# A change to a kernel

A Trainium2 kernel in Tile for eight cores. Each change is traced through the code before it is run; then its result is given, and at the end why.

## The inputs

From the reference program:

~~~python
kernel_name = 'mk_sandwich_d1_jaxref_r4_2019e7'
~~~

The reference program's inputs, by name, type and shape, before any split over the cores:

~~~text
L0_attn_x: bfloat16 [4, 1024, 512]
L0_attn_w_qkv: bfloat16 [1536, 512]
L0_attn_b_qkv: bfloat16 [1536]
L0_attn_w_out: bfloat16 [512, 512]
L0_attn_b_out: bfloat16 [512]
L0_ffn_router_weight: bfloat16 [8, 512]
L0_ffn_gate_up_proj: bfloat16 [8, 704, 512]
L0_ffn_down_proj: bfloat16 [8, 512, 352]
L0_ffn_sh_gate_w: bfloat16 [1408, 512]
L0_ffn_sh_up_w: bfloat16 [1408, 512]
L0_ffn_sh_down_w: bfloat16 [512, 1408]
L0_ffn_shared_gate_w: bfloat16 [1, 512]
~~~

## The kernel

This version passes the check below. Parts that the changes do not touch are left out, as marked.

~~~python
import math
import ml_dtypes
import numpy as np
from concourse import bass, mybir
from concourse.libnrt import PhysicalAddress, get_dma_mask_from_physical, logical_to_physical_core_id
ALL = ("core_a", "core_b", "hbm")
BF = mybir.dt.bfloat16
HF = mybir.dt.float16
F32 = mybir.dt.float32
U32 = mybir.dt.uint32
I32 = mybir.dt.int32
ACT = mybir.ActivationFunctionType
ALU = mybir.AluOpType
AX = mybir.AxisListType
RG = [list(range(8))]
EPS = 1e-5
CAP = 160
NQ = 8 * CAP // 128
NO = 7
ROW = 514
FAR = 1 << 20
def input_shard_spec():
    return {
        "L0_attn_x": (("core_a", "core_b"), "hbm", None),
        "L0_ffn_gate_up_proj": (ALL, None, None),
        "L0_ffn_down_proj": (ALL, None, None),
        "L0_ffn_sh_gate_w": (ALL, None),
        "L0_ffn_sh_up_w": (ALL, None),
        "L0_ffn_sh_down_w": (ALL, None),
    }
def _consts():
# ... lines 32 to 59 left out
    iota8 = np.tile(np.arange(8.0), (128, 1))
    e = np.arange(8)
    tri = np.tile(((e[None, :] < e[:, None]) * 128.0).reshape(1, 64), (128, 1))
    thr = np.tile(CAP + np.arange(4) * 128.0, (128, 1))
    jv = np.tile(np.arange(8.0) * 128.0, (128, 1))
    first = np.tile(np.arange(8.0) * 128.0, (128, 1))
    mid = np.tile(896.0 - 96.0 * np.arange(8.0), (128, 1))
    late = np.tile(224.0 - 32.0 * np.arange(8.0), (128, 1))
# ... lines 68 to 73 left out
def kernel(tc, ins, outs):
    nc = tc.nc
    PE = mybir.EngineType.PE
# ... lines 77 to 84 left out
    hS = nc.dram_tensor("hS", [(NQ + NO) * 128, ROW], HF)
    yD = nc.dram_tensor("yD", [1024, 512], BF)
# ... lines 87 to 90 left out
    ):
        att_cm = tc.sbuf_pool(name="att", bufs=1)
        att = att_cm.__enter__()
        pid = nc.vector.partition_id()
        def psum(shape, dt, name):
            return ps.tile(shape, dt, tag="ps", name=name)
        def psum2(shape, dt, name):
            return ps.tile(shape, dt, tag="sc", name=name)
        order = tc.manual_schedule()
        order.__enter__()
        xs = per.tile([128, 4, 512], BF, tag="xs", name="xs")
# ... lines 102 to 105 left out
        hfc = per.tile([128, 2944], HF, name="hfc_s")
        nc.sync.dma_start(out=hfc[:, 0:128], in_=hfc_d[:, 0:128])
        b12 = att.tile([12, 128], BF, name="b12")
        nc.scalar.dma_start(out=b12[:], in_=ins["L0_attn_b_qkv"][:].rearrange("(a b) -> a b", a=12))
        bfc = per.tile([128, 128], BF, name="bfc_s")
        nc.scalar.dma_start(out=bfc[:], in_=bfc_d[:, :])
        wqkv = per.tile([128, 4, 1536], BF, tag="wqkv", name="wqkv")
# ... lines 113 to 115 left out
        vbias = att.tile([128, 512], BF, name="vbias")
        nc.sync.dma_start(out=vbias[:], in_=ins["L0_attn_b_qkv"][1024:1536].unsqueeze(0).broadcast_to([128, 512]))
        fc = per.tile([128, 512 + 16 + 8 + 8 + 64 + 4 + 8 + 8 + 8 + 8], F32, name="fc_s")
        nc.sync.dma_start(out=fc[:], in_=fc_d[:, :])
        m_gu = att.tile([128, 4, 2, 176], BF, name="m_gu")
        nc.sync.dma_start_transpose(out=m_gu[:, :, 0, :], in_=ins["L0_ffn_sh_gate_w"][:, :])
        nc.sync.dma_start_transpose(out=m_gu[:, :, 1, :], in_=ins["L0_ffn_sh_up_w"][:, :])
        m_egu = att.tile([128, 4, 704], BF, name="m_egu")
        nc.sync.dma_start_transpose(out=m_egu[:], in_=ins["L0_ffn_gate_up_proj"][0, :, :])
        nc.sync.dma_start(out=hfc[:, 896:2944], in_=hfc_d[:, 896:2944])
        m_sd = per.tile([128, 11, 64], BF, name="m_sd")
        nc.sync.dma_start_transpose(out=m_sd[:], in_=ins["L0_ffn_sh_down_w"][:, :])
        wout = att.tile([128, 4, 512], BF, name="wout")
        nc.sync.dma_start_transpose(out=wout[:], in_=ins["L0_attn_w_out"][:, :])
        nc.sync.dma_start(out=hfc[:, 128:896], in_=hfc_d[:, 128:896])
        ednat = att.tile([128, 4, 352], BF, name="ednat")
# ... lines 132 to 134 left out
        rwn = att.tile([9, 512], BF, name="rwn")
        nc.sync.dma_start(out=rwn[0:8, :], in_=ins["L0_ffn_router_weight"][:, :])
        nc.sync.dma_start(out=rwn[8:9, :], in_=ins["L0_ffn_shared_gate_w"][:, :])
        obias = att.tile([1, 512], BF, name="obias")
        nc.sync.dma_start(out=obias[:], in_=ins["L0_attn_b_out"][:].rearrange("(a b) -> a b", a=1))
        pairt = per.tile([128, 8], U32, name="pairt")
        nc.sync.dma_start(out=pairt[:], in_=pair_d[:, :])
        initt = att.tile([128, ROW // 2], U32, name="initt")
        nc.sync.dma_start(out=initt[:], in_=init_d[:, :])
        nc.sync.dma_start(
            out=hS[:, :].rearrange("(j p) r -> p j r", p=128),
            in_=initt[:].bitcast(HF).unsqueeze(1).broadcast_to([128, NQ + NO, ROW]),
        )
        ident = hfc[:, 0:128]
# ... lines 149 to 154 left out
        oddt = fc[:, 528:536]
        iota8 = fc[:, 536:544]
        tri = fc[:, 544:608].rearrange("p (a b) -> p a b", a=8)
        thr = fc[:, 608:612]
        jv = fc[:, 612:620]
        first = fc[:, 620:628]
        late = fc[:, 628:636]
        mid = fc[:, 636:644]
        neghalf = per.tile([128, 4], F32, name="neghalf")
        nc.gpsimd.memset(neghalf[:], -0.5)
        ones = per.tile([1, 128], BF, name="ones")
        nc.gpsimd.memset(ones[:], 1.0)
        bd = att.tile([128, 4, 4, 128], HF, name="bd")
        nc.gpsimd.memset(bd[:], 0.0)
        sloc = att.tile([128, 5, 128], F32, name="sloc")
        nc.gpsimd.memset(sloc[:, 0, :], 0.0)
        nc.scalar.activation(sloc[:, 4, 0:1], sloc[:, 0, 0:1], ACT.Silu)
        warm = psum([128, 512], F32, "warm")
        for _ in range(10):
            nc.tensor.matmul(warm[:], bd[:, 0, 0, :], bd[:, 0].rearrange("p g f -> p (g f)"), start=True, stop=True)
        a_gu = per.tile([128, 8, 8, 176], BF, name="a_gu")
        a_egu = per.tile([128, 8, 4, 704], BF, name="a_egu")
        a_ed = per.tile([128, 8, 3, 512], BF, name="a_ed")
        a_st = per.tile([128, 8, 128], HF, name="a_st")
        m_st = per.tile([128, 128], HF, name="m_st")
        def rstd_of(var, rstd, k):
            ve = wk.tile([128, k], F32, tag=f"ve{k}", name="ve")
            nc.vector.tensor_scalar_add(ve[:], var, EPS)
            nc.gpsimd.tensor_tensor(out=rstd, in0=ve[:], in1=neghalf[:, 0:k], op=ALU.pow)
        def stats(src, mv):
            st = wk.tile([128, 6], F32, tag="st", name="st", bufs=4)
            nc.vector.bn_stats(out=st[:], in_=src)
            nc.vector.bn_aggr(out=mv, in_=st[:])
        u = per.tile([128, 4, 512], HF, name="u")
        sh2 = per.tile([128, 4], F32, name="sh2")
        hT = per.tile([128, 4, 512], HF, name="hT")
        rw_s = per.tile([128, 4, 16], BF, name="rw_s")
        gate = per.tile([128, 512], BF, name="gate")
        w12 = per.tile([128, 2, 4], F32, name="w12")
        posu = per.tile([128, 2, 4], U32, name="posu")
        ej = per.tile([1, 16], I32, name="ej")
        if True:
            zk = att.tile([128, 2 * 4 * ROW], HF, tag="zk", name="zk")
            zT = zk[:, 0:2048].rearrange("p (a b) -> p a b", a=4)
            kd = zk[:, 2048:4096].rearrange("p (a b) -> p a b", a=4)
            mv1 = att.tile([128, 4, 2], F32, name="mv1")
            rs1 = att.tile([128, 4], F32, name="rs1")
            zs = []
            def znorm(t):
                z = wk.tile([128, 512], HF, tag="z", name="z", bufs=4)
                nc.vector.tensor_scalar(
                    out=z[:], in0=xs[:, t, :], scalar1=mv1[:, t, 0:1], scalar2=rs1[:, t : t + 1],
                    op0=ALU.subtract, op1=ALU.mult,
                )
                zs.append(z)
# ... lines 210 to 217 left out
            cc_cm = tc.collective(
                replica_groups=RG,
                shared_outs=[a_gu[:], a_egu[:], a_st[:], m_gu[:], m_egu[:], m_sd[:]],
                sems=3,
            )
            cc = cc_cm.__enter__()
            sems = cc.sems
            def bcast(k, dst, src, pattern, cc=cc, sems=sems):
                inc = cc.remote_dma_broadcast_einops(dst, src, remote_sem=sems[k], repeat=pattern)
                cc.wait_inc(sems[k], inc, acquire=[dst])
            bt = psum2([128, 12], BF, "bt")
            nc.tensor.transpose(bt[:], b12[:], bfc[0:12, 0:12])
            bcol = att.tile([128, 12], F32, name="bcol")
            nc.scalar.copy(bcol[:], bt[:])
            for t in range(4):
                tp = psum([128, 4, 128], HF, "tp")
                for hc in range(4):
                    nc.tensor.transpose(tp[:, hc, :], zs[t][:, hc * 128 : hc * 128 + 128], ident)
                if t < 3:
                    nc.scalar.copy(zT[:, :, t * 128 : t * 128 + 128], tp[:])
                else:
                    nc.vector.tensor_copy(zT[:, :, t * 128 : t * 128 + 128], tp[:])
            qT = att.tile([128, 4, 512], HF, name="qT")
            qdT = att.tile([128, 4, 512], HF, name="qdT")
            kT = att.tile([128, 4, 512], HF, name="kT")
            vv = att.tile([128, 4, 512], HF, name="vv")
            for g in range(4):
                pk = psum2([128, 512], F32, "pk")
                for hc in range(4):
                    nc.tensor.matmul(
# ... lines 248 to 250 left out
            def vproj(t):
                pv = psum([128, 512], F32, "pv")
                for hc in range(4):
                    nc.tensor.matmul(
                        pv[:], zT[:, hc, t * 128 : t * 128 + 128], wqkv[:, hc, 1024:1536], start=hc == 0, stop=hc == 3
                    )
                nc.vector.tensor_tensor(out=vv[:, t, :], in0=pv[:], in1=vbias[:], op=ALU.add)
            def kdecay(n):
                tk = psum2([128, 16, 32], HF, "tk")
                for g in range(4):
                    nc.tensor.transpose(
                        tk[:, 4 * g : 4 * g + 4, :].rearrange("p a b -> p (a b)"), kT[:, g, n * 128 : n * 128 + 128], ident
                    )
                nc.vector.tensor_tensor(
                    out=kd[:, n, :].rearrange("p (h d) -> p h d", h=16),
                    in0=tk[:],
                    in1=kdec.unsqueeze(2).broadcast_to([128, 16, 32]),
                    op=ALU.mult,
                )
            def qproj(g, half):
                ts = slice(half * 256, half * 256 + 256)
                pq = psum([128, 256], F32, "pq")
                for hc in range(4):
                    nc.tensor.matmul(
                        pq[:], wqkv[:, hc, g * 128 : g * 128 + 128], zT[:, hc, ts], start=hc == 0, stop=hc == 3
                    )
                nc.scalar.activation(qT[:, g, ts], pq[:], ACT.Identity, bias=bcol[:, g : g + 1])
            def qdecay(half):
                ts = slice(half * 256, half * 256 + 256)
                for g in range(4):
                    nc.vector.tensor_tensor(
                        out=qdT[:, g, ts].rearrange("p (n c) -> p n c", n=2),
                        in0=qT[:, g, ts].rearrange("p (n c) -> p n c", n=2),
                        in1=qdec[:, g : g + 1, :].broadcast_to([128, 2, 128]),
                        op=ALU.mult,
                    )
            par = att.tile([128, 1], F32, name="par")
            nc.vector.tensor_copy(par[:], oddt[:, bass.ds(pid, 1)])
            lamp = att.tile([128, 512], HF, name="lamp")
# ... lines 290 to 296 left out
            qproj(1, 0)
            up = psum2([128, 4, 4, 32], F32, "up")
            for n in range(4):
                for h in range(16):
                    hs = slice(h * 32, h * 32 + 32)
                    j = h % 4
                    nc.tensor.matmul(
                        up[32 * j : 32 * j + 32, n, h // 4, :], kd[:, n, hs], vv[:, n, hs], start=True, stop=True
                    )
            qproj(2, 0)
            qproj(3, 0)
            nc.vector.tensor_copy(sloc[:, 1, :], up[:, 0].rearrange("p g d -> p (g d)"))
            for n in range(1, 4):
                tmp = wk.tile([128, 128], F32, tag="stmp", name="stmp")
                nc.vector.tensor_mul(tmp[:], sloc[:, n, :], lamn[:, 128:256])
                nc.vector.tensor_add(sloc[:, n + 1, :], tmp[:], up[:, n].rearrange("p g d -> p (g d)"))
            nc.vector.tensor_copy(m_st[:], sloc[:, 4, :])
            bcast(1, a_st[:], m_st[:], "R p f -> S p R f")
            bcast(0, a_gu[:], m_gu[:].rearrange("p a b k -> p (a b) k"), "R p a k -> S p a R k")
            bcast(2, a_egu[:], m_egu[:], "R p a k -> S p R a k")
            mvo = att.tile([128, 4, 2], F32, name="mvo")
            r2 = att.tile([128, 4], F32, name="r2")
            r3 = att.tile([128, 4], F32, name="r3")
            raws = {}
            sTms, oaccs, aTs, pos_ = {}, {}, {}, {}
            def fill(bank, k):
                for _ in range(k):
                    nc.tensor.matmul(bank, wout[:, 0, 0:128], wout[:, 0, :], start=True, stop=True, skip_group_check=True)
            def mask_mul(n, j):
                eng = nc.gpsimd if n == 2 and j > 1 or n == 1 and j > 2 else nc.vector
                eng.tensor_tensor(out=sTms[n][:, j, :], in0=raws[n, j][:], in1=mask[:, j, :], op=ALU.mult)
            def raw_copy(n, j):
                raw = raws[n, j] = att.tile([128, 512], HF, tag="raw", name="raw", bufs=8)
                nc.scalar.copy(raw[:], scs[n][j][:].rearrange("p g c -> p (g c)"))
            scs = {}
            def scores(n, direct=False, copies=True):
                cs = slice(n * 128, n * 128 + 128)
                if n < 2:
                    sTm = sTms[n] = att.tile([128, 4, 512], HF, name=f"sTm{n}")
                else:
                    if n == 2:
                        sTms["late"] = per.tile([128, 2, 4, 512], HF, tag="wqkv", name="sTm_late")
                    sTm = sTms[n] = sTms["late"][:, n - 2]
                sc = scs[n] = [psum2([128, 4, 128], F32, f"sc{j}") for j in range(4)]
                for j in range(4):
                    rw = slice(32 * j, 32 * j + 32)
                    for g in range(4):
                        nc.tensor.matmul(sc[j][:, g, :], kT[rw, g, cs], qT[rw, g, cs], start=True, stop=True)
                for j in range(4 if copies else 0):
                    src = sc[j][:].rearrange("p g c -> p (g c)")
                    if direct and j == 0:
                        nc.vector.tensor_tensor(out=sTm[:, j, :], in0=src, in1=mask[:, j, :], op=ALU.mult)
                    else:
                        raw_copy(n, j)
                        mask_mul(n, j)
            def intra_bank(n, k):
                oaccs[n] = psum([128, 4, 128], F32, "oacc")
                fill(oaccs[n][:].rearrange("p g c -> p (g c)"), k)
            def intra(n, k=0):
                if n not in oaccs:
                    intra_bank(n, 0)
                oacc = oaccs[n]
                fill(oacc[:].rearrange("p g c -> p (g c)"), k)
                for j in (0, 1, 2, 3):
                    for g in range(4):
                        h = 4 * g + j
                        nc.tensor.matmul(
                            oacc[32 * j : 32 * j + 32, g, :],
                            vv[:, n, h * 32 : h * 32 + 32],
                            sTms[n][:, j, g * 128 : g * 128 + 128],
                            start=g == 0, stop=False, skip_group_check=True,
                        )
            def states():
                carry = att.tile([128, 4, 128], HF, name="carry")
                nc.vector.tensor_tensor(
                    out=carry[:], in0=a_st[:, bass.ds(pid & 6, 1), :].broadcast_to([128, 4, 128]),
                    in1=lamp[:].rearrange("p (n f) -> p n f", n=4), op=ALU.mult,
                )
                tot = att.tile([128, 4, 128], HF, name="tot")
                nc.vector.tensor_add(tot[:], carry[:], sloc[:, 0:4])
                for j in range(4):
                    rw = slice(32 * j, 32 * j + 32)
                    dst = bd[rw].rearrange("p n g f -> p (n g) f")[:, :, 32 * j : 32 * j + 32]
                    src = tot[rw].rearrange("p n (g d) -> p (n g) d", g=4)
                    nc.vector.tensor_copy(dst, src)
            def inter(n):
                cs = slice(n * 128, n * 128 + 128)
                for g in range(4):
                    nc.tensor.matmul(
                        oaccs[n][:, g, :], bd[:, n, g, :], qdT[:, g, cs], start=False, stop=g == 3, skip_group_check=True
                    )
            def inter_copy(n):
                aT = aTs[n] = att.tile([128, 4, 128], HF, tag="aT", name="aT", bufs=2)
                nc.scalar.copy(aT[:], oaccs[n][:])
            sto = {}
            def po_bank(t, k):
                po = pos_[t] = psum2([128, 512], F32, "po")
                fill(po[:], k)
            def proj(t, k=0):
                if t not in pos_:
                    po_bank(t, k)
                po = pos_[t]
                nc.tensor.matmul(po[:], ones[:], obias[:], start=True, stop=False)
                for g in range(4):
                    nc.tensor.matmul(po[:], aTs[t][:, g, :], wout[:, g, :], start=False, stop=g == 3)
            def rsqrt(dst, var):
                rstd_of(var, dst, 1)
            def bs_o(t):
                sto[t] = wk.tile([128, 6], F32, tag="st", name="st", bufs=4)
                nc.vector.bn_stats(out=sto[t][:], in_=pos_[t][:])
            def ag_o(t):
                nc.vector.bn_aggr(out=mvo[:, t, :], in_=sto[t][:])
                rsqrt(r2[:, t : t + 1], mvo[:, t, 1:2])
            su = att.tile([128, 4], F32, name="su")
            ssu = att.tile([128, 4], F32, name="ssu")
            mu = att.tile([128, 4], F32, name="mu")
            m2 = att.tile([128, 4], F32, name="m2")
            def mk_u(t):
                nc.vector.scalar_tensor_tensor(
                    out=u[:, t, :], in0=pos_[t][:], scalar=r2[:, t : t + 1], in1=xs[:, t, :],
                    op0=ALU.mult, op1=ALU.add, accum_out=su[:, t : t + 1],
                )
                sq = wk.tile([128, 512], HF, tag="z", name="sq", bufs=4)
                nc.scalar.activation(
                    sq[:], u[:, t, :], ACT.Square, scale=512.0 ** -0.5, accum_out=ssu[:, t : t + 1]
                )
            def mean_u(t):
                c = slice(t, t + 1)
                nc.vector.tensor_scalar_mul(mu[:, c], su[:, c], 1.0 / 512)
                nc.vector.tensor_scalar(
                    out=m2[:, c], in0=mu[:, c], scalar1=mu[:, c], scalar2=EPS, op0=ALU.mult, op1=ALU.subtract
                )
            def var_u(t):
                c = slice(t, t + 1)
                nc.vector.tensor_sub(m2[:, c], ssu[:, c], m2[:, c])
                nc.gpsimd.tensor_tensor(out=r3[:, c], in0=m2[:, c], in1=neghalf[:, c], op=ALU.pow)
            def norm(t):
                nc.vector.tensor_scalar(
                    out=hrow[:, 0, t, 0:512], in0=u[:, t, :], scalar1=mu[:, t : t + 1], scalar2=r3[:, t : t + 1],
                    op0=ALU.subtract, op1=ALU.mult,
                )
            def htrans(t, both=False):
                tp2 = psum([128, 4, 128], HF, "tp2")
                for hc in range(4):
                    nc.tensor.transpose(tp2[:, hc, :], hrow[:, 0, t, hc * 128 : hc * 128 + 128], ident)
                m = 2 if both else 4
                nc.scalar.copy(hT[:, 0:m, t * 128 : t * 128 + 128], tp2[:, 0:m])
                if both:
                    nc.vector.tensor_copy(hT[:, m:4, t * 128 : t * 128 + 128], tp2[:, m:4])
            gv = a_gu[:].rearrange("p a r k -> p a (r k)")
            acts = []
            gts, gus = {}, {}
            def gate_mm(half):
                ts = slice(half * 256, half * 256 + 256)
                gp = psum([128, 256], F32, "gp")
                for hc in range(4):
                    nc.tensor.matmul(
                        gp[:], rw_s[:, hc, 8:9].broadcast_to([128, 128]), hT[:, hc, ts], start=hc == 0, stop=hc == 3
                    )
                gt = gts[half] = wk.tile([128, 256], F32, tag="z", name="gt", bufs=4)
                nc.scalar.activation(gt[:], gp[:], ACT.Tanh, scale=0.5)
            def gate_post(half):
                ts = slice(half * 256, half * 256 + 256)
                nc.vector.tensor_scalar(
                    out=gate[:, ts], in0=gts[half][:], scalar1=0.5, scalar2=0.5, op0=ALU.mult, op1=ALU.add
                )
            def gu_mm(half, b, mid=None):
                if not acts:
                    acts.append(per.tile([128, 11, 512], BF, tag="wqkv", name="act"))
                ts = slice(half * 256, half * 256 + 256)
                bs = slice(b * 128, b * 128 + 128)
                pg = psum2([128, 256], F32, "pg")
                pu = psum2([128, 256], F32, "pu")
                gus[half, b] = pg, pu
                for hc in range(4):
                    nc.tensor.matmul(pg[:], gv[:, 2 * hc, bs], hT[:, hc, ts], start=hc == 0, stop=hc == 3)
                if mid:
                    mid()
                for hc in range(4):
                    nc.tensor.matmul(pu[:], gv[:, 2 * hc + 1, bs], hT[:, hc, ts], start=hc == 0, stop=hc == 3)
            def gu_post(half, b):
                ts = slice(half * 256, half * 256 + 256)
                pg, pu = gus[half, b]
                sg = wk.tile([128, 256], BF, tag="sg", name="sg", bufs=2)
                nc.scalar.activation(sg[:], pg[:], ACT.Silu)
                nc.vector.tensor_mul(sg[:], sg[:], gate[:, ts])
                nc.vector.tensor_mul(acts[0][:, b, ts], pu[:], sg[:])
            def gu_evac(half, b):
                pg, pu = gus[half, b]
                sg = gus[half, b] = att.tile([128, 2, 256], BF, tag="raw", name="sgu", bufs=8)
                nc.scalar.activation(sg[:, 0], pg[:], ACT.Silu)
                nc.scalar.copy(sg[:, 1], pu[:])
            def gu_mul(half, b):
                ts = slice(half * 256, half * 256 + 256)
                sg = gus[half, b]
                nc.vector.tensor_mul(sg[:, 0], sg[:, 0], gate[:, ts])
                nc.vector.tensor_mul(acts[0][:, b, ts], sg[:, 0], sg[:, 1])
            def shared_gu(half, lo, hi):
                for b in range(lo, hi):
                    gu_mm(half, b)
                    gu_post(half, b)
            m_eds = []
            def own_down(b):
                if not b:
                    m_eds.append(per.tile([128, 3, 512], BF, tag="xs", name="m_ed"))
                m_ed = m_eds[0]
                lo = (0, 128, 224)[b]
                td = psum([128, 4, 128], BF, "td")
                for a in range(4):
                    nc.tensor.transpose(td[:, a, :], ednat[:, a, lo : lo + 128], bfc[:])
                nc.scalar.copy(m_ed[:, b, :], td[:].rearrange("p a b -> p (a b)"))
                if b == 2:
                    nc.vector.memset(m_ed[0:32, 2, :], 0.0)
            def router_w():
                rT = psum([128, 4, 16], BF, "rT")
                for hc in range(4):
                    nc.tensor.transpose(rT[:, hc, 0:9], rwn[:, hc * 128 : hc * 128 + 128], bfc[0:9, 0:9])
                nc.scalar.copy(rw_s[:, :, 0:9], rT[:, :, 0:9])
            hrow_t = att.tile([128, 2 * 4 * ROW], HF, tag="zk", name="hrow")
            hrow = hrow_t[:].rearrange("p (k t r) -> p k t r", k=2, t=4)
            nc.gpsimd.tensor_copy(
                hrow.rearrange("p k t r -> p (k t) r")[:, :, 512:514].bitcast(U32), pairt[:].unsqueeze(2)
            )
            scores(0, True)
            for g in range(4):
                qproj(g, 1)
            qdecay(0)
            scores(1, True)
            router_w()
            intra(0)
            states()
            scores(2)
            intra_bank(1, 3)
            scores(3, copies=False)
            intra(1, 2)
            inter(0)
            inter(1)
            for j in range(4):
                raw_copy(3, j)
                if j < 2:
                    inter_copy(j)
            qdecay(1)
            for j in range(4):
                mask_mul(3, j)
            proj(0, 2)
            bs_o(0)
            ag_o(0)
            proj(1)
            bs_o(1)
            ag_o(1)
            intra(2)
            inter(2)
            inter_copy(2)
            intra(3)
            inter(3)
            mk_u(0)
            mean_u(0)
            inter_copy(3)
            mk_u(1)
            mean_u(1)
            proj(2)
            var_u(0)
            bs_o(2)
            ag_o(2)
            var_u(1)
            proj(3)
            norm(0)
            bs_o(3)
            ag_o(3)
            mk_u(2)
            mean_u(2)
            norm(1)
            htrans(0)
            htrans(1)
            mk_u(3)
            mean_u(3)
            var_u(2)
            gate_mm(0)
            gu_mm(0, 0)
            lg = psum([128, 4, 16], F32, "lg")
            ls = att.tile([128, 4, 16], F32, name="ls")
            mx = att.tile([128, 4, 8], F32, name="mx")
            mi = att.tile([128, 4, 8], U32, name="mi")
            def logits(lo, hi):
                for t in range(lo, hi):
                    for hc in range(4):
                        nc.tensor.matmul(
                            lg[:, t, 0:8], hT[:, hc, t * 128 : t * 128 + 128], rw_s[:, hc, 0:8],
                            start=hc == 0, stop=hc == 3,
                        )
            def picks(lo, hi):
                nc.vector.tensor_copy(ls[:, lo:hi, 0:8], lg[:, lo:hi, 0:8])
                for t in range(lo, hi):
                    nc.vector.max(out=mx[:, t, :], in_=ls[:, t, 0:8])
                for t in range(lo, hi):
                    nc.vector.max_index(out=mi[:, t, :], in_max=mx[:, t, :], in_values=ls[:, t, 0:8])
            mif = att.tile([128, 2, 4], F32, name="mif")
            oh = att.tile([128, 2, 4, 8], F32, name="oh")
            ms = att.tile([128, 4, 8], HF, name="ms")
            tt = None
            rkf = att.tile([128, 4, 8], F32, name="rkf")
            rkm = att.tile([128, 4, 8], F32, name="rkm")
            base2 = att.tile([128, 8], F32, name="base2")
            cmp_ = att.tile([128, 8, 4], F32, name="cmp_")
            ntl = att.tile([128, 8], F32, name="ntl")
            cs_ = att.tile([128, 8, 8], F32, name="cs_")
            base = att.tile([128, 8], F32, name="base")
            slot = att.tile([128, 4, 8], F32, name="slot")
            prod = att.tile([128, 2, 4, 8], F32, name="prod")
            posf = att.tile([128, 8], F32, name="posf")
            def bc48(v):
                return v.unsqueeze(1).broadcast_to([128, 4, 8])
            var_u(3)
            norm(2)
            htrans(2)
            gu_mm(0, 1)
            gu_evac(0, 0)
            norm(3)
            htrans(3, True)
            gate_post(0)
            gu_evac(0, 1)
            logits(0, 3)
            picks(0, 3)
            gu_mm(0, 2, lambda: logits(3, 4))
            for t in range(4):
                nc.gpsimd.tensor_copy(hrow[:, 1, t, 0:512], hrow[:, 0, t, 0:512])
            gu_evac(0, 2)
            gu_mm(0, 3)
            gu_evac(0, 3)
            picks(3, 4)
            nc.vector.tensor_copy(mif[:], mi[:, :, 0:2].rearrange("p t k -> p k t"))
            nc.vector.tensor_tensor(
                out=oh[:].rearrange("p k t e -> p (k t) e"),
                in0=iota8.unsqueeze(1).broadcast_to([128, 8, 8]),
                in1=mif[:].rearrange("p k t -> p (k t)").unsqueeze(2).broadcast_to([128, 8, 8]),
                op=ALU.is_equal,
            )
            nc.vector.tensor_add(ms[:], oh[:, 0], oh[:, 1])
            rk = psum([128, 8, 8], F32, "rk")
            rkv = rk[:].rearrange("p a b -> p (a b)")
            msv = ms[:].rearrange("p a b -> p (a b)")
            tt = psum([128, 8], F32, "tt")
            for t in range(4):
                nc.tensor.matmul(tt[:], ones_h, ms[:, t, :], start=t == 0, stop=t == 3)
            nc.tensor.matmul(rkv[:, 0:32], upper, msv, start=True, stop=False, skip_group_check=True)
            for q in range(1, 4):
                nc.tensor.matmul(
                    rkv[:, 8 * q : 32], ones_h, msv[:, 0 : 32 - 8 * q], start=False, stop=q == 3, skip_group_check=True
                )
            gu_mm(0, 4)
            gu_evac(0, 4)
            gu_mm(0, 5)
            gu_evac(0, 5)
            nc.vector.tensor_tensor(
                out=cmp_[:], in0=tt[:].unsqueeze(2).broadcast_to([128, 8, 4]),
                in1=thr.unsqueeze(1).broadcast_to([128, 8, 4]), op=ALU.is_gt,
            )
            nc.vector.scalar_tensor_tensor(
                out=rkm[:], in0=rk[:, 0:4, :], scalar=127.5, in1=bc48(mid), op0=ALU.is_gt, op1=ALU.mult
            )
            nc.vector.tensor_reduce(out=ntl[:], in_=cmp_[:], axis=AX.X, op=ALU.add)
            nc.vector.tensor_tensor(out=rkf[:], in0=rk[:, 0:4, :], in1=bc48(first), op=ALU.add)
            nc.vector.tensor_tensor(out=cs_[:], in0=tri, in1=ntl[:].unsqueeze(1).broadcast_to([128, 8, 8]), op=ALU.mult)
            nc.vector.tensor_add(rkf[:], rkf[:], rkm[:])
            nc.vector.tensor_reduce(out=base[:], in_=cs_[:], axis=AX.X, op=ALU.add)
            nc.vector.tensor_add(base2[:], base[:], late)
            nc.vector.scalar_tensor_tensor(
                out=slot[:], in0=rk[:, 0:4, :], scalar=CAP - 0.5, in1=bc48(base2[:]), op0=ALU.is_gt, op1=ALU.mult
            )
            nc.vector.tensor_add(slot[:], slot[:], rkf[:])
            nc.vector.tensor_tensor(
                out=prod[:].rearrange("p k t e -> p k (t e)"),
                in0=oh[:].rearrange("p k t e -> p k (t e)"),
                in1=slot[:].rearrange("p t e -> p (t e)").unsqueeze(1).broadcast_to([128, 2, 32]),
                op=ALU.mult,
            )
            nc.vector.tensor_reduce(
                out=posf[:], in_=prod[:].rearrange("p k t e -> p (k t) e"), axis=AX.X, op=ALU.add
            )
            nc.vector.tensor_copy(posu[:].rearrange("p k t -> p (k t)"), posf[:])
            gu_mm(0, 6)
            for b in range(6):
                gu_mul(0, b)
            ende = att.tile([1, 8], F32, name="ende")
            nc.vector.scalar_tensor_tensor(
                out=ende[:], in0=ntl[0:1], scalar=128.0, in1=base[0:1], op0=ALU.mult, op1=ALU.add
            )
            ecmp = att.tile([1, 8, 8], F32, name="ecmp")
            nc.vector.tensor_tensor(
                out=ecmp[:], in0=ende[:].unsqueeze(1).broadcast_to([1, 8, 8]),
                in1=jv[0:1].unsqueeze(2).broadcast_to([1, 8, 8]), op=ALU.is_le,
            )
            ejf = att.tile([1, 16], F32, name="ejf")
            nc.vector.tensor_reduce(out=ejf[:, 0:8], in_=ecmp[:], axis=AX.X, op=ALU.add)
            nc.vector.tensor_scalar_min(ejf[:, 0:8], ejf[:, 0:8], 7.0)
            nc.vector.tensor_reduce(out=ejf[:, 8:9], in_=ntl[0:1], axis=AX.X, op=ALU.add)
            nc.vector.tensor_copy(ej[:, 0:9], ejf[:, 0:9])
            dm = att.tile([128, 4], F32, name="dm")
            nc.vector.tensor_sub(dm[:], mx[:, :, 0], mx[:, :, 1])
            th = att.tile([128, 8], F32, name="th")
            nc.scalar.activation(th[:, 0:4], dm[:], ACT.Tanh, scale=0.5)
            nc.vector.tensor_scalar(out=w12[:, 0], in0=th[:, 0:4], scalar1=0.5, scalar2=0.5, op0=ALU.mult, op1=ALU.add)
            nc.vector.tensor_scalar(out=w12[:, 1], in0=th[:, 0:4], scalar1=-0.5, scalar2=0.5, op0=ALU.mult, op1=ALU.add)
            nc.vector.scalar_tensor_tensor(
                out=sh2[:], in0=mvo[:, :, 0], scalar=-1.0, in1=r2[:], op0=ALU.mult, op1=ALU.mult
            )
            for b in range(7, 11):
                gu_mm(0, b)
                gu_post(0, b - 1)
                nc.scalar.activation(u[:, b - 7, :], u[:, b - 7, :], ACT.Identity, bias=sh2[:, b - 7 : b - 6])
# ... lines 707 to 711 left out
            for t in range(4):
                for k in range(2):
                    i = nc.gpsimd.indirect_dma_start(
                        out=hS[:, :],
                        out_offset=bass.IndirectOffsetOnAxis(ap=posu[:, k, t : t + 1], axis=0),
                        in_=hrow[:, k, t, :],
                        in_offset=None,
                    )
                    for p in scat:
                        tc.declare_no_dep(i.ins, p.ins, reason="slots are unique")
                    scat.append(i)
            gate_mm(1)
            gate_post(1)
            shared_gu(1, 0, 11)
        cc_cm.__exit__(None, None, None)
# ... lines 727 to 729 left out
        a_sd = ffn.tile([128, 11, 8, 64], BF, name="a_sd")
        if True:
            act = acts[0]
            dg = ffn.tile([128, 2, 4, 128], HF, name="dg")
# ... lines 734 to 736 left out
            XT = ffn.tile([128, 4, NQ * 128], HF, name="XT")
            ids = ffn.tile([128, NQ, 2], HF, name="ids")
            tick = ffn.tile([1, 4], HF, name="tick")
# ... lines 740 to 745 left out
            _, (nlate,) = nc.values_load_multi_w_load_instructions(
                ej[0:1, 8:9], min_val=0, max_val=NO,
                skip_runtime_bounds_check_because="8 experts with at most 512 of 1024 pairs",
            )
            def segments(j):
                if j < 8:
                    return [(0, 128, j)]
                return [(32 * q, 32, 4 * (j - 8) + q) for q in range(4)]
            def expert_act(eg, eu, late="", bufs=3):
                es = ffn.tile([128, 352], BF, tag="es" + late, name="es", bufs=bufs)
                nc.scalar.activation(es[:], eg[:], ACT.Silu)
                at = ffn.tile([128, 352], BF, tag="at" + late, name="at", bufs=bufs)
                nc.vector.tensor_mul(at[:], eu[:], es[:])
                return at
            ats, aT2s = {}, {}
            def gate_up(j):
                eg = psum2([128, 352], F32, "eg")
                eu = psum2([128, 352], F32, "eu")
                for dst, lo in ((eg, 0), (eu, 352)):
                    for hc in range(4):
                        for p0, m, e in segments(j):
                            nc.tensor.matmul(
                                dst[p0 : p0 + m, :],
                                XT[:, hc, j * 128 + p0 : j * 128 + p0 + m],
                                a_egu[:, e, hc, lo : lo + 352],
                                start=hc == 0, stop=hc == 3, skip_group_check=True,
                            )
                ats[j] = expert_act(eg, eu)
            def at_transposed(at, late="", bufs=3):
                ap_ = psum([128, 3, 128], BF, "ap_")
                for b, lo in enumerate((0, 128, 224)):
                    nc.tensor.transpose(ap_[:, b, :], at[:, lo : lo + 128], bfc[:])
                aT2 = ffn.tile([128, 3, 128], BF, tag="aT2" + late, name="aT2", bufs=8 if bufs > 1 else 1)
                nc.vector.tensor_copy(aT2[:], ap_[:])
                return aT2
            yscat = []
            Y = ffn.tile([128, 2, 4, 512], BF, name="Y")
            yv = yD[:, :].rearrange("(k t p) h -> p k t h", k=2, p=128)
            def store_y(py, id_col, late="", bufs=4):
                ys = ffn.tile([128, 512], BF, tag="ys" + late, name="ys", bufs=bufs)
                nc.scalar.copy(ys[:], py[:])
                return nc.gpsimd.indirect_dma_start(
                    out=yD[:, :],
                    out_offset=bass.IndirectOffsetOnAxis(ap=id_col.bitcast(U32), axis=0),
                    in_=ys[:],
                    in_offset=None,
                    bounds_check=1023,
                    oob_is_err=False,
                )
            def down(j):
                py = psum([128, 512], F32, "py")
                for b in range(3):
                    for p0, m, e in segments(j):
                        nc.tensor.matmul(
                            py[p0 : p0 + m, :], aT2s[j][:, b, p0 : p0 + m], a_ed[:, e, b, :],
                            start=b == 0, stop=b == 2, skip_group_check=True,
                        )
                i = store_y(py, ids[:, j, :])
                for p in yscat:
                    tc.declare_no_dep(i.ins, p.ins, reason="pair rows are unique, and none of chunk 0 past the whole tiles")
                yscat.append(i)
            pfs = {}
            def shared_down(t, lo=0, hi=11):
                if lo == 0:
                    pfs[t] = psum2([128, 512], F32, "pf")
                for b in range(lo, hi):
                    nc.tensor.matmul(
                        pfs[t][:], act[:, b, t * 128 : t * 128 + 128], a_sd[:, b].rearrange("p r k -> p (r k)"),
                        start=b == 0, stop=False,
                    )
            def late_tile(k):
                rows = slice((NQ + k) * 128, (NQ + k) * 128 + 128)
                _, (e,) = nc.values_load_multi_w_load_instructions(
                    ej[0:1, k : k + 1], engines=[PE], min_val=0, max_val=7,
                    skip_runtime_bounds_check_because="ej counts experts and is clamped to 7",
                )
                xr = ffn.tile([128, 512], HF, tag="xr", name="xr")
                nc.sync.dma_start(out=xr[:], in_=hS[rows, 0:512])
                idk = ffn.tile([128, 2], HF, tag="idk", name="idk")
                nc.sync.dma_start(out=idk[:], in_=hS[rows, 512:514])
                xp = psum([128, 4, 128], HF, "xp")
                for hc in range(4):
                    nc.tensor.transpose(xp[:, hc, :], xr[:, hc * 128 : hc * 128 + 128], ident)
                xt = ffn.tile([128, 4, 128], HF, tag="xt", name="xt")
                nc.vector.tensor_copy(xt[:], xp[:])
                eg = psum([128, 352], F32, "eg")
                eu = psum([128, 352], F32, "eu")
                for dst, lo in ((eg, 0), (eu, 352)):
                    for hc in range(4):
                        nc.tensor.matmul(
                            dst[:], xt[:, hc, :], a_egu[:, bass.ds(e, 1), hc, lo : lo + 352], start=hc == 0, stop=hc == 3
                        )
                aT2 = at_transposed(expert_act(eg, eu, "l", 1), "l", 1)
                py = psum([128, 512], F32, "py")
                for b in range(3):
                    nc.tensor.matmul(py[:], aT2[:, b, :], a_ed[:, bass.ds(e, 1), b, :], start=b == 0, stop=b == 2)
                store_y(py, idk[:], "l", 1)
            for j in range(NQ):
                if j != 8:
                    gate_up(j)
                if j == 0:
                    for q in range(3):
                        nc.gpsimd.tensor_copy(tick[:, q : q + 1], XT[0:1, 0, parts[q] : parts[q] + 1])
                    cc2 = tc.collective(replica_groups=RG, shared_outs=[a_ed[:], a_sd[:], tick[:]], sems=2)
                    cc = cc2.__enter__()
                    bcast(1, a_ed[:], m_eds[0][:], "R p a k -> S p R a k", cc, cc.sems)
                    bcast(0, a_sd[:], m_sd[:], "R p a k -> S p a R k", cc, cc.sems)
                    cc2.__exit__(None, None, None)
                if j == 8:
# ... lines 855 to 860 left out
                    gate_up(8)
                elif j >= 1 and j < 8:
                    aT2s[j - 1] = at_transposed(ats[j - 1])
            for j in (8, 9):
                aT2s[j] = at_transposed(ats[j])
                down(j)
            with tc.If(nlate > 0):
                for k in range(NO):
                    if k == 0:
                        late_tile(0)
                    else:
                        with tc.If(nlate > k):
                            late_tile(k)
        a_out = a_egu[:].rearrange("p a b c -> p (a b c)")[:, 0:16384].rearrange("p (t r h) -> p t r h", t=4, r=8)
        with tc.collective(replica_groups=RG, shared_outs=[a_out], sems=4) as cc:
            sems = cc.sems
            ov = out[:, :, :].rearrange("b (s t p) h -> t p (b s) h", s=2, p=128)
            mv4 = ffn.tile([128, 4, 2], F32, name="mv4")
            r4 = ffn.tile([128, 4], F32, name="r4")
            sty = {}
            def combine(t):
                for k in range(2):
                    nc.tensor.matmul(pfs[t][:], dg[:, k, t, :], Y[:, k, t, :], start=False, stop=k == 1)
            def bs_y(t):
                sty[t] = wk.tile([128, 6], F32, tag="st", name="st", bufs=4)
                nc.vector.bn_stats(out=sty[t][:], in_=pfs[t][:])
            def ag_y(t):
                nc.vector.bn_aggr(out=mv4[:, t, :], in_=sty[t][:])
                rstd_of(mv4[:, t, 1:2], r4[:, t : t + 1], 1)
            def emit(t):
                fn = ffn.tile([128, 512], HF, tag="fn", name="fn", bufs=2)
# ... lines 892 to 939 left out
~~~

## The check

Each version is built for the chip and then run in the instruction-level simulator with its race detector on. The run must end, and the outputs must be finite and agree with the reference within bounds. A version can fail by a data race, a semaphore race, a deadlock, NaN or inf, wrong values, a read of memory that it has not written, or a refusal by the build. The simulator fills memory that was never written with NaN and refuses most reads of bytes that still belong to an earlier tile. Tile gives a tile its slot at its first write; tiles of one tag take their slots in the order in which the code first writes them, while other ready work may be reordered; a deadlock over slots is found when the kernel is built. The race detector takes semaphore waits and drains, with what follows from them, as order. Queue order serves between TensorE's matmuls and transposes, except in the row-tile case below; on another engine it does not order a compute instruction's write after an earlier compute instruction's read, whatever the distance. It also counts as data races, when nothing orders them, two engines on one PSUM bank and 32-partition quadrant, reads included; two matmuls from different row tiles of one tiling mode into one bank and quadrant; and two Pool instructions in which different Q7 cores both read or both write the same 16 partitions, the cores being counted from each operand's start partition. A wait on an engine's compute instruction covers its earlier compute instructions. Most reads of SBUF or PSUM bytes last written under another tensor's name are refused, padding included.

## Change 1, to the kernel above

~~~diff
--- before.py
+++ after.py
@@ -313,7 +313,6 @@
             nc.vector.tensor_copy(m_st[:], sloc[:, 4, :])
             bcast(1, a_st[:], m_st[:], "R p f -> S p R f")
             bcast(0, a_gu[:], m_gu[:].rearrange("p a b k -> p (a b) k"), "R p a k -> S p a R k")
-            bcast(2, a_egu[:], m_egu[:], "R p a k -> S p R a k")
             mvo = att.tile([128, 4, 2], F32, name="mvo")
             r2 = att.tile([128, 4], F32, name="r2")
             r3 = att.tile([128, 4], F32, name="r3")
@@ -390,7 +389,7 @@
                 nc.scalar.copy(aT[:], oaccs[n][:])
             sto = {}
             def po_bank(t, k):
-                po = pos_[t] = psum2([128, 512], F32, "po")
+                po = pos_[t] = psum([128, 512], F32, "po") if t < 2 else psum2([128, 512], F32, "po")
                 fill(po[:], k)
             def proj(t, k=0):
                 if t not in pos_:
@@ -443,6 +442,8 @@
                 nc.scalar.copy(hT[:, 0:m, t * 128 : t * 128 + 128], tp2[:, 0:m])
                 if both:
                     nc.vector.tensor_copy(hT[:, m:4, t * 128 : t * 128 + 128], tp2[:, m:4])
+            def fill_ps(k):
+                fill(psum([128, 512], F32, "idle")[:], k)
             gv = a_gu[:].rearrange("p a r k -> p a (r k)")
             acts = []
             gts, gus = {}, {}
@@ -524,24 +525,27 @@
             scores(1, True)
             router_w()
             intra(0)
+            intra_bank(1, 2)
             states()
+            bcast(2, a_egu[:], m_egu[:], "R p a k -> S p R a k")
             scores(2)
-            intra_bank(1, 3)
+            intra(1, 3)
+            inter(0)
+            inter_copy(0)
+            inter(1)
+            inter_copy(1)
             scores(3, copies=False)
-            intra(1, 2)
-            inter(0)
-            inter(1)
             for j in range(4):
                 raw_copy(3, j)
-                if j < 2:
-                    inter_copy(j)
             qdecay(1)
-            for j in range(4):
-                mask_mul(3, j)
-            proj(0, 2)
+            mask_mul(3, 0)
+            mask_mul(3, 1)
+            proj(0, 1)
             bs_o(0)
             ag_o(0)
+            mask_mul(3, 2)
             proj(1)
+            mask_mul(3, 3)
             bs_o(1)
             ag_o(1)
             intra(2)
@@ -549,9 +553,9 @@
             inter_copy(2)
             intra(3)
             inter(3)
+            inter_copy(3)
             mk_u(0)
             mean_u(0)
-            inter_copy(3)
             mk_u(1)
             mean_u(1)
             proj(2)
@@ -563,11 +567,12 @@
             norm(0)
             bs_o(3)
             ag_o(3)
+            htrans(0)
+            norm(1)
+            fill_ps(2)
+            htrans(1)
             mk_u(2)
             mean_u(2)
-            norm(1)
-            htrans(0)
-            htrans(1)
             mk_u(3)
             mean_u(3)
             var_u(2)
@@ -590,7 +595,6 @@
                     nc.vector.max(out=mx[:, t, :], in_=ls[:, t, 0:8])
                 for t in range(lo, hi):
                     nc.vector.max_index(out=mi[:, t, :], in_max=mx[:, t, :], in_values=ls[:, t, 0:8])
-            mif = att.tile([128, 2, 4], F32, name="mif")
             oh = att.tile([128, 2, 4, 8], F32, name="oh")
             ms = att.tile([128, 4, 8], HF, name="ms")
             tt = None
@@ -599,36 +603,34 @@
             base2 = att.tile([128, 8], F32, name="base2")
             cmp_ = att.tile([128, 8, 4], F32, name="cmp_")
             ntl = att.tile([128, 8], F32, name="ntl")
-            cs_ = att.tile([128, 8, 8], F32, name="cs_")
+            cs_ = att.tile([128, 8, 9], F32, name="cs_")
+            nc.gpsimd.tensor_copy(cs_[:, :, 8:9], late.unsqueeze(2))
             base = att.tile([128, 8], F32, name="base")
             slot = att.tile([128, 4, 8], F32, name="slot")
             prod = att.tile([128, 2, 4, 8], F32, name="prod")
-            posf = att.tile([128, 8], F32, name="posf")
             def bc48(v):
                 return v.unsqueeze(1).broadcast_to([128, 4, 8])
             var_u(3)
             norm(2)
+            gu_evac(0, 0)
             htrans(2)
-            gu_mm(0, 1)
-            gu_evac(0, 0)
             norm(3)
-            htrans(3, True)
-            gate_post(0)
-            gu_evac(0, 1)
+            htrans(3)
             logits(0, 3)
             picks(0, 3)
-            gu_mm(0, 2, lambda: logits(3, 4))
+            gu_mm(0, 1, lambda: logits(3, 4))
+            gu_evac(0, 1)
             for t in range(4):
                 nc.gpsimd.tensor_copy(hrow[:, 1, t, 0:512], hrow[:, 0, t, 0:512])
+            gu_mm(0, 2)
             gu_evac(0, 2)
             gu_mm(0, 3)
             gu_evac(0, 3)
             picks(3, 4)
-            nc.vector.tensor_copy(mif[:], mi[:, :, 0:2].rearrange("p t k -> p k t"))
             nc.vector.tensor_tensor(
-                out=oh[:].rearrange("p k t e -> p (k t) e"),
-                in0=iota8.unsqueeze(1).broadcast_to([128, 8, 8]),
-                in1=mif[:].rearrange("p k t -> p (k t)").unsqueeze(2).broadcast_to([128, 8, 8]),
+                out=oh[:],
+                in0=iota8.unsqueeze(1).unsqueeze(1).broadcast_to([128, 2, 4, 8]),
+                in1=mi[:, :, 0:2].rearrange("p t k -> p k t").unsqueeze(3).broadcast_to([128, 2, 4, 8]),
                 op=ALU.is_equal,
             )
             nc.vector.tensor_add(ms[:], oh[:, 0], oh[:, 1])
@@ -656,10 +658,9 @@
             )
             nc.vector.tensor_reduce(out=ntl[:], in_=cmp_[:], axis=AX.X, op=ALU.add)
             nc.vector.tensor_tensor(out=rkf[:], in0=rk[:, 0:4, :], in1=bc48(first), op=ALU.add)
-            nc.vector.tensor_tensor(out=cs_[:], in0=tri, in1=ntl[:].unsqueeze(1).broadcast_to([128, 8, 8]), op=ALU.mult)
+            nc.vector.tensor_tensor(out=cs_[:, :, 0:8], in0=tri, in1=ntl[:].unsqueeze(1).broadcast_to([128, 8, 8]), op=ALU.mult)
             nc.vector.tensor_add(rkf[:], rkf[:], rkm[:])
-            nc.vector.tensor_reduce(out=base[:], in_=cs_[:], axis=AX.X, op=ALU.add)
-            nc.vector.tensor_add(base2[:], base[:], late)
+            nc.vector.tensor_reduce(out=base2[:], in_=cs_[:], axis=AX.X, op=ALU.add)
             nc.vector.scalar_tensor_tensor(
                 out=slot[:], in0=rk[:, 0:4, :], scalar=CAP - 0.5, in1=bc48(base2[:]), op0=ALU.is_gt, op1=ALU.mult
             )
@@ -670,14 +671,17 @@
                 in1=slot[:].rearrange("p t e -> p (t e)").unsqueeze(1).broadcast_to([128, 2, 32]),
                 op=ALU.mult,
             )
-            nc.vector.tensor_reduce(
-                out=posf[:], in_=prod[:].rearrange("p k t e -> p (k t) e"), axis=AX.X, op=ALU.add
-            )
-            nc.vector.tensor_copy(posu[:].rearrange("p k t -> p (k t)"), posf[:])
+            with nc.allow_low_precision(reason="one integer and seven zeros"):
+                nc.vector.tensor_reduce(
+                    out=posu[:].rearrange("p k t -> p (k t)"), in_=prod[:].rearrange("p k t e -> p (k t) e"),
+                    axis=AX.X, op=ALU.add,
+                )
             gu_mm(0, 6)
+            gate_post(0)
             for b in range(6):
                 gu_mul(0, b)
             ende = att.tile([1, 8], F32, name="ende")
+            nc.vector.tensor_sub(base[0:1], base2[0:1], late[0:1])
             nc.vector.scalar_tensor_tensor(
                 out=ende[:], in0=ntl[0:1], scalar=128.0, in1=base[0:1], op0=ALU.mult, op1=ALU.add
             )
~~~

### Trace

1. The diff, hunk by hunk.
 - `bcast(2, a_egu...)` leaves its place after `bcast(0, ...)`: sems[2], m_egu, a_egu.
 - `po_bank`: t<2 now takes tag "ps" instead of "sc", one 2 KiB bank.
 - `fill_ps`: a "ps" tile "idle" that only PE writes.
 - Scores section: `intra_bank(1, 2)` before `states()`, bcast(2) after it; intra(1), inter(0/1) and their copies before `scores(3)`; `mask_mul(3, j)` spread between proj(0) and proj(1).
 - `inter_copy(3)` before mk_u(0); htrans(0), a fill and htrans(1) before mk_u(2).
 - mif and posf removed; cs_ becomes [128,8,9] with column 8 written by Pool from `late`.
 - gu_evac, htrans, logits and gate_post reordered; logits(3,4) runs inside gu_mm(0,1).
 - oh compares iota8 with mi (U32) in 4-D form.
 - The reduce of cs_ goes to base2; the reduce of prod goes to posu (U32); base[0:1] comes from a subtraction.

2. Broadcast 2. Could the move let sems[2] or a_egu be met by something else, or make a cycle across cores? `bcast` uses `sems[k]`, with k = 1, 0, 2 once each, so sems[2] still has one increment source. `states()` reads a_st, filled by bcast(1), which every core issues before its own `states()`. If the wait sits on a queue, what is in front of it is local work plus bcast(1) and bcast(0). Pool's next work, mask_mul(2,2), can only be delayed. a_egu's readers are `gate_up` and later, and m_egu is not rewritten. No cycle follows.

3. "ps" slots. The pool's bufs are in lines 87 to 90, left out. Four sc tiles live together in `scores` put sc at four or more of the eight banks, leaving at most four for ps. First writes are: rT, oacc0, oacc1, po0, po1, oacc2, oacc3, tp2_0, idle, tp2_1, gp0, tp2_2, tp2_3, lg, tt, rk. Greatest live set in the order of the code: po0 and po1 stay until mk_u(0) and mk_u(1), and oacc2 and oacc3 are written before those, but oacc2 is read by inter_copy(2) before oacc3's first write, so three. With four slots, po0 takes a free slot, po1 takes rT's (read by `nc.scalar.copy(rw_s...)`), oacc2 takes oacc0's and oacc3 takes oacc1's. Both were read by inter_copy(0) and inter_copy(1), earlier in the code. tp2_0 can take a slot of oacc2 or oacc3, freed by inter_copy(2) and inter_copy(3), or po0's, freed by mk_u(0), and norm(0) already follows that on DVE. idle and tp2_1 take whichever slots are free by then. Four slots suffice. With three, oacc3 would take oacc2's slot after inter_copy(2), but the printed lines do not give that count.

4. "sc" slots. Scores(2) takes four, freed by raw_copy(2, j). Scores(3) takes the same four, freed by raw_copy(3, j). po2 and po3 follow, then pg/pu of gu_mm(0,0), freed by `gu_evac(0, 0)`. ACT runs raw_copy(2,·), inter_copy(0), inter_copy(1), raw_copy(3,·). inter_copy(0) needs PE's inter(0), which stands before scores(3) on PE, so PE and ACT do not wait in a ring. Row tiles 32j reuse a bank only after an ACT read, which a semaphore orders.

5. Tag "raw", 8 slots: numbers 0–2 are n=0 (j=0 is direct), 3–5 n=1, 6–9 n=2, 10–13 n=3. For numbers 8–13 the slots of 0–5, released by mask_mul(0,·) and mask_mul(1,·), are enough. For the six sgu tiles, 14–19, the slots of 6–11 are enough, released by mask_mul(2,·) and mask_mul(3,0..1). All precede in the code.

6. Tags "aT" (2) and "z" (4). aT2 needs proj(0) and aT3 needs proj(1), both before their copies. gt0 is written by Tanh after the sq tiles and read by `gate_post(0)`, now after gu_mm(0,6). The next z tile is gt1 in gate_mm(1), later still. The gate columns 0:256 are first read in gu_mul(0, b), directly after gate_post(0), so that read finds them written.

7. Accumulation in oacc1. Is fill data left in the sum? `intra_bank(1, 2)` and intra's fill of 3 set every written bit. Then for j = 0..3 the g=0 matmul has start=True and clears bank × quadrant j; g = 1..3 find clear bits and overwrite. This matches the PSUM page of the Trainium skill on first_mm. inter(1) then adds on all columns, with bd from states(), emitted earlier. For po0, `start=True` with ones/obias clears after the fill; the bank's tag does not matter.

8. lg. `picks(0, 3)` reads lg on DVE while logits(3,4) writes the same bank inside gu_mm(0,1). Is that a bank conflict? It is one tensor, and Tile serialises same-bank accesses of two engines within a tensor, so PE waits for the `tensor_copy` of lg. The start flag clears bits and leaves data. hT columns 384:512 come from the whole copy in `htrans(3)`, before the mid call.

9. cs_ and base2. Pool writes `cs_[:, :, 8:9]` from `late.unsqueeze(2)`, both [128,8,1]; DVE writes columns 0:8; the reduce reads all 9. So base2[e] = sum(tri·ntl) + late[e], equal to the former base + late. Every read byte is written under the name cs_. Pool touches SBUF only, from partition 0. base[0:1] = base2 − late is exact on small integers, and its reader `ende` comes next. The other 127 rows of base have no printed reader.

10. oh. in0 is iota8 with steps 0,0,1; in1 is mi with steps 1,8,0; the counts are 2,4,8. That is three free dims. The DVE scalar-operand page of the Trainium skill gives a layout of three 3-D patterns, and the SBUF page counts partitions apart, so it fits. The U32 and F32 streams are each converted to fp32 on read, and indices 0..7 are exact. The comparison therefore equals the old one through mif. A builder check on mixed dtypes is not visible here.

11. posu. A reduce of F32 into U32 sums one integer and seven zeros, exact whatever the accumulation; `allow_low_precision` covers the builder's check. Viewed `p (k t)`, posu has [128,8], matching the input [128,8,8] on X. The scatter reads posu afterwards.

12. Space. cs_ grows by 32 B while mif and posf give back 64 B; no sum is needed. Whether lines 707 to 711 name mif or posf cannot be seen.

13. fill_ps. idle is written by PE with start and stop set and never read; its slot goes back after PE's own instruction, and the next user is again PE, in queue order. wout is an att tile written once and still held.

14. Weighing. No certain fault was found. The riskiest new access is po0/po1 in "ps" beside oacc2/oacc3, closed by `inter_copy(0)` and `inter_copy(1)` standing before them; the mixed-dtype is_equal is a lesser build risk. The forecast is a pass.

Verdict before the run: it passes the check (chance of passing: 82 in 100).

### Result

The version passed the check.

## Why change 1 passed

A near version read memory that it had not written, or went out of bounds:

~~~text
concourse.bass_interp.WorkerFailure: Worker process crashed during simulation: 1 (exit code 1), 3 (exit code 1), 5 (exit code 1), 6 (exit code 1), 7 (exit code 1), 8 (exit code 1)
Worker 1 raised RuntimeError: Attempt to read data for sbuf tensor gate_180 (id: 35) accessed memory that's uninitialized
(The other workers' errors are in this exception's `raised`, and on stderr.)
~~~

From that version to this one:

~~~diff
--- before.py
+++ after.py
@@ -678,4 +678,5 @@
                 )
             gu_mm(0, 6)
+            gate_post(0)
             for b in range(6):
                 gu_mul(0, b)
~~~

The place that could most easily have broken is the `gate` tile. Change 1 takes `gate_post(0)` out of its old position, between `htrans(3, True)` and `gu_evac(0, 1)`. `gate_post(0)` is what writes `gate[:, 0:256]`. The first reader is `gu_mul(0, b)`, through `nc.vector.tensor_mul(sg[:, 0], sg[:, 0], gate[:, ts])`, run for b = 0 to 5 after `gu_mm(0, 6)`. The `gu_evac` calls in between use `pg` and `pu` but not `gate`.

The added `gate_post(0)`, directly before `for b in range(6):`, writes those 256 columns ahead of the first read. Its input `gts[0]` was written by the Tanh in `gate_mm(0)`; the next `gt`, under the same tag "z", belongs to `gate_mm(1)`, after the scatters.

The near version differs by that one line. `gate_post(0)` was then gone from its old place and stood nowhere new, so `gu_mul(0, 0)` likely was the reader that met unwritten bytes. The message names the tensor `gate_180` as "uninitialized" but not the instruction. The deciding rule, from the check and its message, is that most reads of never-written memory are refused, this one of `gate` included; Tile orders accesses that exist and cannot supply a missing write.

The trace in hindsight. The forecast was right. Step 6 closed the deciding point: "The gate columns 0:256 are first read in gu_mul(0, b), directly after gate_post(0)". Step 14 nevertheless named "po0/po1 in "ps"" as the riskiest access. Step 5's count holds: raw tiles number 3+3+4+4 = 14, so 0–13; the sgu tiles are 14–19. Step 4's "only after an ACT read" is false for `sc[0]` of `scores(0, True)` and `scores(1, True)`: with `direct`, `nc.vector.tensor_tensor` on DVE reads that bank, and a semaphore orders that read too, so its conclusion stands. Step 1's "spread between proj(0) and proj(1)" is inexact: `mask_mul(3, 0)` and `mask_mul(3, 1)` stand before `proj(0, 1)`, only `mask_mul(3, 2)` stands between the two, and `mask_mul(3, 3)` follows `proj(1)`; nothing in the forecast rests on it. Steps 3 and 12 rested on left-out lines (pool sizes; lines 707 to 711). The pass settles the doubts over the ps slots and the mixed-dtype `is_equal` for the build and simulator; on a chip, not run.

To carry over. When a change moves a helper that is the only writer of a tile's columns, check that the call reappears and stands before the first reader in the code.
